# A change to a kernel

A Trainium2 kernel in raw Bass. Each change is traced through the code before it is run; then its result is given, and at the end why.

## The inputs

The reference program's inputs, by name, type and shape:

~~~text
dense_ctx: float32 [512, 16]
ids: int32 [512, 39]
tbl_0: float32 [125000, 16]
tbl_1: float32 [125000, 16]
tbl_2: float32 [1250, 16]
tbl_3: float32 [1250, 16]
tbl_4: float32 [12500, 16]
tbl_5: float32 [1000, 16]
tbl_6: float32 [1250, 16]
tbl_7: float32 [125000, 16]
tbl_8: float32 [1000, 16]
tbl_9: float32 [1000, 16]
tbl_10: float32 [1000, 16]
tbl_11: float32 [1250, 16]
tbl_12: float32 [1250, 16]
tbl_13: float32 [1250, 16]
tbl_14: float32 [1250, 16]
tbl_15: float32 [1250, 16]
tbl_16: float32 [12500, 16]
tbl_17: float32 [1000, 16]
tbl_18: float32 [12500, 16]
tbl_19: float32 [1000, 16]
tbl_20: float32 [1250, 16]
tbl_21: float32 [125000, 16]
tbl_22: float32 [125000, 16]
tbl_23: float32 [125000, 16]
tbl_24: float32 [1250, 16]
tbl_25: float32 [125000, 16]
tbl_26: float32 [125000, 16]
tbl_27: float32 [1000, 16]
tbl_28: float32 [125000, 16]
tbl_29: float32 [12500, 16]
tbl_30: float32 [12500, 16]
tbl_31: float32 [1000, 16]
tbl_32: float32 [1250, 16]
tbl_33: float32 [12500, 16]
tbl_34: float32 [12500, 16]
tbl_35: float32 [125000, 16]
tbl_36: float32 [1250, 16]
tbl_37: float32 [125000, 16]
tbl_38: float32 [1250, 16]
W_top1: float32 [400, 512]
b_top1: float32 [512]
W_top2: float32 [512, 256]
b_top2: float32 [256]
W_top3: float32 [256, 1]
L0_rec_W0: float32 [128, 1521]
L0_rec_b0: float32 [128]
L0_rec_W1: float32 [128, 4992]
L0_rec_b1: float32 [128]
L0_rec_W2: float32 [128, 4992]
L0_rec_b2: float32 [128]
~~~

## The kernel

This version passes the check below. Parts that the changes do not touch are left out, as marked.

~~~python
from contextlib import ExitStack
import concourse.bass as bass
from concourse import mybir
F32 = mybir.dt.float32
F32R = mybir.dt.float32r
I32 = mybir.dt.int32
ALU = mybir.AluOpType
ACT = mybir.ActivationFunctionType
AX = mybir.AxisListType
P = 128
BATCH, FIELDS, DIM, HID = 512, 39, 16, 128
CTX = 16
TOP1, TOP2 = 512, 256
TILE_B = P // DIM
TILES = 4
GROUP_B = TILE_B * TILES
GROUP_N = P * TILES
GROUPS = BATCH // GROUP_B
NT = GROUPS * TILES
QUARTERS = P // GROUP_B
PER_Q = -(-FIELDS // QUARTERS)
SHORT_Q = FIELDS - PER_Q * (QUARTERS - 1)
COLS = QUARTERS * PER_Q
REPS, CHUNKS = 3, 7
ROWS = REPS * FIELDS
LAST_ROWS = 2 * FIELDS
HALF = (FIELDS - 1) // 2
BANK_F = 4
BANKS = -(-FIELDS // BANK_F)
LAST_F = FIELDS - BANK_F * (BANKS - 1)
GRAM = FIELDS + 1
ACT_BANKS = (1, 2, 4, 5, 7, 8, 9)
DVE_BANKS = (0, 3, 6)
N_ACT, N_DVE = len(ACT_BANKS), len(DVE_BANKS)
ACT_RING, DVE_RING = 4, 2
RING = ACT_RING + DVE_RING
N_ACC = 2
BEGINS = DVE_BANKS[0:N_ACC]
PARTS = N_ACC * BANK_F + 1
DVE_ORDER = (("sum before", 8), ("scale", 0), ("sum before", 9), ("scale", 3), ("sum", 1), ("sum", 2),
             ("sum", 4), ("fold before", 0), ("scale", 6), ("sum", 5), ("sum", 7), ("sum", 6))
SEAM_ORDER = tuple(x for x in DVE_ORDER if x[0] != "fold before") + (("fold before", 0),)
SUM_ORDER = (1, 2, 4, 5, 7, 6, 8, 9)
N_SUM = len(SUM_ORDER)
GRAM_AT = 3
GRAM_COPY_AT = 4
GATHERS_OF_TILE = (2, 4, 4, 0)
LAYER0_SLOTS = ((0, 4), (0, 9), (1, 4), (1, 8), (2, 4), (2, 9), (3, 4))
HIGH_SLOT = (3, 4)
FIRST_LAYER0_SLOTS = ((1, 8), (2, 0), (2, 2), (2, 5), (2, 8), (3, 1), (3, 4))
FIRST_DIMS_SLOT = (0, 9)
NEXT_DIMS = 3
AGAIN_Q = 2
ROWS_D = FIELDS + AGAIN_Q * PER_Q
STORES = QUARTERS + AGAIN_Q
W2_FIRST = 5
W2_SLOTS = ((4, 6), (4, 9), (5, 6), (5, 9), (6, 9))
W2_PIECES = (0, 5, 10)
LOW_AT = 4
Z0_TILE = 1
DIMS_SLOT = (0, 2)
Z0_HIGH_SLOT = (2, 7)
WARM = 24
DIMS_TURN = 7
EARLY = 4
PLAIN = 8
SPLIT_RING = 4
CTX_AT = (0, 32, 64)
CTX_ROWS = CTX_AT[2] + CTX
H1_AT, H2_AT = 0, TOP1 // P
CTX_TURN_SLOT, CTX_COPY_SLOT = (1, 1), (1, 2)
def fields_of(m):
    return BANK_F if m < BANKS - 1 else LAST_F
def tower(nc, dense_ctx, ids, table, bases, W_top1, b_top1, W_top2, b_top2, W_top3,
          W0, b0, W1, b1, W2, b2, out):
    ctx = ExitStack()
    with ctx:
        def sb(name, shape, dt=F32):
            return ctx.enter_context(nc.sbuf_tensor(name, shape, dt))
        def pb(name):
            return ctx.enter_context(nc.psum_tensor(name, [P, 512], F32))
        def sem(name):
            return ctx.enter_context(nc.semaphore(name))
        ident = sb("ident", [P, P])
        mask = sb("mask", [P, TILE_B])
        ids_all = sb("ids_all", [P, GROUPS, PER_Q], I32)
        base = sb("base", [P, PER_Q], I32)
        idx = [sb(f"idx{u}", [P, PER_Q], I32) for u in range(2)]
# ... lines 89 to 92 left out
        x0a = sb("x0a", [P, TILES, COLS])
        x0t3 = sb("x0t3", [P, TILES, ROWS])
        x0r = sb("x0r", [ROWS, GROUP_N])
        late = sb("late", [P, CHUNKS * GROUP_N])
        x1h = [sb(f"x1h{u}", [P, GROUP_N], F32R) for u in range(2)]
        x1l = [sb(f"x1l{u}", [P, GROUP_N], F32R) for u in range(2)]
        w0t = sb("w0t", [ROWS, CHUNKS, HID])
        w1h = sb("w1h", [P, FIELDS * HID], F32R)
        w1l = sb("w1l", [P, FIELDS * HID], F32R)
        w2t = sb("w2t", [P, FIELDS, HID])
        b1c = sb("b1c", [P, HID])
        acc = [sb(f"acc{u}", [P, HID, PARTS]) for u in range(2)]
        x2 = [sb(f"x2_{u}", [P, HID]) for u in range(2)]
        bdiag = [sb(f"bdiag{u}", [P, TILE_B, GRAM]) for u in range(2)]
        spare = [sb(f"spare{i}", [P, BATCH], F32R) for i in range(8)]
        ctx_w = sb("ctx_w", [CTX_ROWS, TOP1], F32R)
        ctx_x = sb("ctx_x", [CTX_ROWS, BATCH], F32R)
        gram = sb("gram", [P, GRAM, BATCH])
        z0 = sb("z0", [P, BATCH])
        x1s = sb("x1s", [P, GROUP_B, DIM])
        b0c = sb("b0c", [P, 1])
        b2c = sb("b2c", [P, 1])
        b2s = sb("b2s", [P, 1])
        wt3 = sb("wt3", [P, TOP2 // P])
        bt1 = sb("bt1", [P, TOP1 // P])
        bt2 = sb("bt2", [P, TOP2 // P])
        dctx = sb("dctx", [P, BATCH // P, CTX_ROWS])
        yrow = x0r[0:1, :]
        flat = gram[:, :, :].rearrange("p c b -> p (c b)")
        w1raw = flat[:, 0:FIELDS * HID]
        w0raw = flat[:, 10240:10240 + FIELDS * FIELDS]
        w0sym = flat[:, 12288:12288 + CHUNKS * ROWS]
        pairs = late[0:ROWS, :].rearrange("p (c n) -> p c n", c=CHUNKS)
        wt1 = late[:, 0:3 * TOP1].rearrange("p (c n) -> p c n", c=3)
        wt2 = late[:, 3 * TOP1:3 * TOP1 + TOP1 // P * TOP2].rearrange("p (c n) -> p c n", n=TOP2)
        wt1c = late[0:CTX_ROWS, 5 * GROUP_N:6 * GROUP_N]
        wt1h, wt1l = spare[0:3], spare[3:6]
        z1_at, z2_at = (slice(k * BATCH, (k + 1) * BATCH) for k in range(SPLIT_RING - 2, SPLIT_RING))
        zh = [spare[6][:, :], w1h[:, z1_at], w1h[:, z2_at]]
        zl = [spare[7][:, :], w1l[:, z1_at], w1l[:, z2_at]]
        h1 = [gram[:, H1_AT + c, :] for c in range(TOP1 // P)]
        h2 = [gram[:, H2_AT + c, :] for c in range(TOP2 // P)]
        shifted = [flat[:, 13312 + i * TILES * ROWS:13312 + (i + 1) * TILES * ROWS].rearrange("p (t r) -> p t r", t=TILES)
                   for i in range(4)]
        w2h, w2l = w1h, w1l
        gram_h = [b[:, :] for b in x1h] + [w1h[:, i * BATCH:(i + 1) * BATCH] for i in range(SPLIT_RING - 2)]
        gram_l = [b[:, :] for b in x1l] + [w1l[:, i * BATCH:(i + 1) * BATCH] for i in range(SPLIT_RING - 2)]
        x0d = nc.dram_tensor("x0_scratch", [2, ROWS_D, GROUP_N], F32, kind="Internal").ap()
        yb = [pb(f"yb{i}") for i in range(RING)]
        ya, yd = yb[0:ACT_RING], yb[ACT_RING:RING]
        p0 = pb("p0")
        pq = pb("pq")
        ids_in = sem("ids_in")
        ids_rest = sem("ids_rest")
        idx_ready = sem("idx_ready")
# ... lines 148 to 151 left out
        w1_in = sem("w1_in")
        w2_in = [sem(f"w2_in{h}") for h in range(len(W2_PIECES) - 1)]
        w2_turned = sem("w2_turned")
        w2_back = sem("w2_back")
# ... lines 156 to 165 left out
        sp_waited = sem("sp_waited")
        x0a_in = sem("x0a_in")
        x0t_in = [sem(f"x0t_in{u}") for u in range(2)]
        x0t3_ready = sem("x0t3_ready")
        x0_turned = sem("x0_turned")
        x0r_ready = sem("x0r_ready")
        x0d_out = sem("x0d_out")
        x0r_in = sem("x0r_in")
        rolled_in = [sem(f"rolled_in{h}") for h in range(2)]
        pairs_ready = sem("pairs_ready")
        l0_early = sem("l0_early")
        l0_done = sem("l0_done")
        x1h_ready = sem("x1h_ready")
        x1l_ready = sem("x1l_ready")
        z0_ready = sem("z0_ready")
        bank_ready = sem("bank_ready")
        act_scaled = sem("act_scaled")
        dve_scaled = sem("dve_scaled")
        summed = sem("summed")
        x2_ready = sem("x2_ready")
        bdiag_ready = sem("bdiag_ready")
        gram_done = sem("gram_done")
        gram_copied = sem("gram_copied")
        w2_high = sem("w2_high")
        w2_low = sem("w2_low")
# ... lines 191 to 206 left out
        h1_ready = sem("h1_ready")
        h2_done = sem("h2_done")
        h2_ready = sem("h2_ready")
        y_done = sem("y_done")
        y_ready = sem("y_ready")
        y_out = sem("y_out")
        def y_bank(t, m):
            if m in ACT_BANKS:
                return ya[(t * N_ACT + ACT_BANKS.index(m)) % ACT_RING]
            return yd[(t * N_DVE + DVE_BANKS.index(m)) % DVE_RING]
        def sums_by(T, m):
            return T * N_SUM + SUM_ORDER.index(m) + 1
        def at_least(T, n):
            return not isinstance(T, int) or T >= n
        W_BANKS = -(-FIELDS // 4)
        W0_BANKS = -(-CHUNKS // 4)
        TURNS = W0_BANKS + W_BANKS + W2_FIRST
        def w2_columns(b0, b1):
            return slice(4 * b0 * HID, min(4 * b1, FIELDS) * HID)
        def w2_piece(b):
            return sum(b >= cut for cut in W2_PIECES[1:])
        def w2_before(T, m):
            return sum(slot < (T, m) for slot in W2_SLOTS)
        def split_weights(b):
            j = PLAIN + 4 * b
            return j * HID, min(j + 4, FIELDS) * HID
        W2_SPLITS = -(-(FIELDS - PLAIN) // 4)
        w2flat = w2t[:, :, :].rearrange("p j h -> p (j h)")
        def samples(eng, g, u, quarters):
            for h in quarters:
                eng.dma_start(embt[u * GROUP_B:(u + 1) * GROUP_B, :, h * PER_Q:(h + 1) * PER_Q],
                              embq[u][h * GROUP_B:(h + 1) * GROUP_B, :, :]).then_inc(embt_in, 16)
        def columns(eng, dst, u, done, tiles):
            for t in tiles:
                b = u * GROUP_B + t * TILE_B
                eng.dma_start(dst[:, t, :], embt[b:b + TILE_B, :, :]).then_inc(done, 16)
        block = ctx.enter_context(nc.Block())
        @block.sync
        def _(sp):
            sp.dma_start(ids_all[:, 0, :], ids[:, 0, :]).then_inc(ids_in, 16)
            sp.dma_start(ids_all[:, 1:GROUPS, :], ids[:, 1:GROUPS, :]).then_inc(ids_rest, 16)
            sp.dma_start(w0raw, W0).then_inc(w0_in, 16)
            sp.dma_start(w1raw, W1).then_inc(w1_in, 16)
# ... lines 250 to 255 left out
            def store_rows(g, u):
                if at_least(g, 3):
                    sp.wait_ge(pairs_ready, (g - 1) * CHUNKS)
                    sp.sem_inc(sp_waited, 1)
                for k in range(STORES):
                    q = k % QUARTERS
                    n = PER_Q if q < QUARTERS - 1 else SHORT_Q
                    row = q * PER_Q + k // QUARTERS * FIELDS
                    first = x0d[u, row:row + n, :]
                    dst = bass.AP(first.tensor, first.offset, [[DIM, GROUP_B], [GROUP_N, n], [1, DIM]])
                    sp.dma_start(dst, emb[u][q * GROUP_B:(q + 1) * GROUP_B, 0:n, :]).then_inc(x0d_out, 16)
            def load_rows(g, u):
                sp.wait_ge(x0d_out, g * (16 * STORES))
                sp.sem_inc(sp_waited, 1)
                sp.wait_ge(pairs_ready, g * CHUNKS)
                first = x0d[u, 0:FIELDS, :]
                sp.dma_start(x0r[0:ROWS, :], bass.AP(first.tensor, first.offset, [[0, REPS], [GROUP_N, FIELDS], [1, GROUP_N]])
                             ).then_inc(x0r_in, 16)
            def load_rolled(g, u):
                for h, (c0, c1) in enumerate(((0, EARLY), (EARLY, CHUNKS))):
                    sp.wait_ge(l0_done if h == 1 else l0_early, g)
                    for q in range(REPS):
                        n = c1 - c0 - (1 if q == REPS - 1 and c1 == CHUNKS else 0)
                        first = x0d[u, c0 + CHUNKS * q:c0 + CHUNKS * q + FIELDS, :]
                        row = first.ap[0][0]
                        src = bass.AP(first.tensor, first.offset, [[row, FIELDS], [row, n], [1, GROUP_N]])
                        sp.dma_start(pairs[q * FIELDS:(q + 1) * FIELDS, c0:c0 + n, :], src).then_inc(rolled_in[h], 16)
            def load_w2(h):
                w = w2_columns(W2_PIECES[h], W2_PIECES[h + 1])
                sp.dma_start(w2flat[:, w], W2[:, w]).then_inc(w2_in[h], 16)
            def prepare(g, u):
                sp.wait_ge(embq_ready, g + 1)
                samples(sp, g, u, range(QUARTERS))
                store_rows(g, u)
                if isinstance(g, int) and g == 2:
                    load_w2(1)
                load_rows(g, u)
                load_rolled(g, u)
            def period(g, u, more=2):
                if more > 0:
                    if at_least(g, 1):
                        sp.wait_ge(act_scaled, g * (TILES * N_ACT))
                        sp.sem_inc(sp_waited, 1)
                        sp.wait_ge(dve_scaled, g * (TILES * N_DVE))
                        sp.sem_inc(sp_waited, 1)
                        sp.wait_ge(bdiag_ready, g * TILES)
                        sp.sem_inc(sp_waited, 1)
                    sp.wait_ge(embt_in, (g + 2) * (16 * QUARTERS))
                    columns(sp, x0t[1 - u], 1 - u, x0t_in[1 - u], range(TILES))
                if more > 1:
                    prepare(g + 2, u)
            sp.wait_ge(embq_ready, 1)
            samples(sp, 0, 0, range(0, QUARTERS // 2))
            sp.wait_ge(embt_in, 16 * QUARTERS)
            columns(sp, x0a, 0, x0a_in, range(0, TILES // 2))
            columns(sp, x0t[0], 0, x0t_in[0], range(TILES))
            sp.wait_ge(gathered[1], 16 * PER_Q)
            store_rows(1, 1)
            sp.wait_ge(embq_ready, 2)
            samples(sp, 1, 1, range(QUARTERS))
            load_rows(1, 1)
            load_rolled(1, 1)
            period(0, 0)
            sp.wait_ge(consts, 10)
            for at in CTX_AT:
                sp.dma_start(dctx[:, :, at:at + CTX], dense_ctx.rearrange("(c p) n -> p c n", p=P)).then_inc(ctx_in, 16)
            period(1, 1)
            with sp.Fori(1, GROUPS // 2 - 1) as it:
                period(it * 2, 0)
                period(it * 2 + 1, 1)
            period(GROUPS - 2, 0, 1)
            sp.wait_ge(l0_done, GROUPS)
            sp.dma_start(wt1, W_top1[0:3 * P, :].rearrange("(c p) n -> p c n", p=P)).then_inc(dense_in, 16)
            sp.wait_ge(late_clear, 1)
            for at in CTX_AT:
                sp.dma_start(wt1c[at:at + CTX, :], W_top1[3 * P:3 * P + CTX, :]).then_inc(dense_in, 16)
            sp.dma_start(wt2, W_top2.rearrange("(c p) n -> p c n", p=P)).then_inc(dense_in, 16)
            sp.wait_ge(y_ready, 1)
            sp.dma_start(out.rearrange("b n -> n b"), yrow).then_inc(y_out, 16)
            sp.wait_ge(y_out, 16)
        @block.gpsimd
        def _(pool):
            def rows_of(g, u):
                pool.tensor_tensor(idx[u][:, 0:SHORT_Q], ids_all[:, g, 0:SHORT_Q] if isinstance(g, int) else
                                   ids_all[:, bass.ds(g, 1), 0:SHORT_Q].rearrange("p g i -> p (g i)"),
                                   base[:, 0:SHORT_Q], ALU.add).then_inc(idx_ready, 1)
                n = (QUARTERS - 1) * GROUP_B
                pool.tensor_tensor(idx[u][0:n, SHORT_Q:PER_Q], ids_all[0:n, g, SHORT_Q:PER_Q] if isinstance(g, int) else
                                   ids_all[0:n, bass.ds(g, 1), SHORT_Q:PER_Q].rearrange("p g i -> p (g i)"),
                                   base[0:n, SHORT_Q:PER_Q], ALU.add).then_inc(idx_ready, 1)
            def gather(u, i):
                n = P if i < SHORT_Q else (QUARTERS - 1) * GROUP_B
                pool.indirect_dma_start(emb[u][0:n, i, :], None, table[:, :],
                                        bass.IndirectOffsetOnAxis(idx[u][0:n, i:i + 1], 0)).then_inc(gathered[u], 16)
# ... lines 350 to 380 left out
            for i in range(PER_Q):
                if i < CHUNKS:
                    pool.wait_ge(pairs_ready, i + 1)
                gather(0, i)
            def spread(g, t, u):
                T = g * TILES + t
                if t == 0:
                    pool.wait_ge(x0t_in[u], (g + 2 - u) * (8 * TILES))
                if at_least(T, 2):
                    pool.wait_ge(gram_done, T - 1)
                pool.tensor_tensor(bdiag[t % 2][:, :, 0:FIELDS],
                                   mask[:, :, None].to_broadcast([P, TILE_B, FIELDS]),
                                   x0t[u][:, t, None, 0:FIELDS].to_broadcast([P, TILE_B, FIELDS]),
                                   ALU.mult).then_inc(bdiag_ready, 1)
            def sum_dims(g, u):
                steps = DIM.bit_length() - 1
                pool.wait_ge(x1l_ready, g + 1)
                pool.tensor_tensor(x1s[:, :, :], x1h[u][:, :].bitcast(F32).rearrange("p (b d) -> p b d", d=DIM),
                                   x1l[u][:, :].bitcast(F32).rearrange("p (b d) -> p b d", d=DIM), ALU.add).then_inc(z0_part, 1)
                for k in range(1, steps):
                    n = DIM >> k
                    pool.wait_ge(z0_part, g * steps + k)
                    pool.tensor_tensor(x1s[:, :, 0:n], x1s[:, :, 0:n], x1s[:, :, n:2 * n], ALU.add).then_inc(z0_part, 1)
                pool.wait_ge(z0_part, (g + 1) * steps)
                pool.tensor_tensor(z0[:, bass.ds(g * GROUP_B, GROUP_B)], x1s[:, :, 0], x1s[:, :, 1], ALU.add).then_inc(z0_ready, 1)
            def pair_chunk(g, c):
                rows = ROWS if c < CHUNKS - 1 else LAST_ROWS
                if c == 0:
                    pool.wait_ge(x0r_in, g * 16)
                if c in (0, EARLY):
                    pool.wait_ge(rolled_in[c // EARLY], g * (16 * REPS))
                pool.tensor_tensor(pairs[0:rows, c, :], pairs[0:rows, c, :], x0r[0:rows, :],
                                   ALU.mult).then_inc(pairs_ready, 1)
            def period(g, u, after):
                todo = list(range(PER_Q)) if after > 2 else []
                for t in range(TILES):
                    if t == 0 and after > 2:
                        pool.wait_ge(embq_ready, g + 2)
                        pool.wait_ge(x0d_out, (g + 1) * (16 * STORES))
                        rows_of(g + 3, 1 - u)
                        pool.wait_ge(idx_ready, 2 * (g + 4))
                    spread(g, t, u)
                    if t == Z0_TILE:
                        sum_dims(g, u)
                    for i in range(GATHERS_OF_TILE[t]):
                        if todo:
                            gather(1 - u, todo.pop(0))
                    if t == 0 and after > 0:
                        for c in range(EARLY, CHUNKS):
                            pair_chunk(g + 1, c)
                    if t == TILES - 1 and after > 1:
                        for c in range(EARLY):
                            pair_chunk(g + 2, c)
            for c in range(EARLY):
                pair_chunk(1, c)
            period(0, 0, 3)
            with pool.Fori(0, GROUPS // 2 - 2) as it:
                period(it * 2 + 1, 1, 3)
                period(it * 2 + 2, 0, 3)
            period(GROUPS - 3, 1, 2)
            period(GROUPS - 2, 0, 1)
            pool.wait_ge(l0_done, GROUPS)
            pool.memset(wt1c, 0.0).then_inc(late_clear, 1)
            def split_dense(t):
                if t == 0:
                    pool.wait_ge(dense_in, 16 * 5)
                    for c in range(3):
                        pool.tensor_copy(wt1h[c][:, :], wt1[:, c, :]).then_inc(dense_split, 1)
                if t == 1:
                    pool.wait_ge(dense_split, 3)
                    for c in range(3):
                        pool.tensor_tensor(wt1l[c][:, :], wt1[:, c, :], wt1h[c][:, :].bitcast(F32),
                                           ALU.subtract).then_inc(dense_split, 1)
                if t == 2:
                    low = slice(CTX_AT[2], CTX_AT[2] + CTX)
                    pool.wait_ge(late_clear, 1)
                    pool.tensor_copy(ctx_w[:, :], wt1c).then_inc(dense_split, 1)
                    pool.wait_ge(dense_split, 7)
                    pool.tensor_tensor(ctx_w[low, :], wt1c[low, :], ctx_w[low, :].bitcast(F32), ALU.subtract).then_inc(dense_split, 1)
                    pool.wait_ge(dense_split, 8)
            for t in range(TILES):
# ... lines 462 to 465 left out
            pool.wait_ge(z_high, 1)
            pool.tensor_tensor(zl[0], z0[:, :], zh[0].bitcast(F32), ALU.subtract).then_inc(z_low, 1)
            for b in range(W2_SPLITS):
                lo, hi = split_weights(b)
                pool.wait_ge(w2_high, b + 1)
                pool.tensor_tensor(w2l[:, lo:hi], w2flat[:, lo:hi], w2h[:, lo:hi].bitcast(F32),
                                   ALU.subtract).then_inc(w2_low, 1)
            pool.wait_ge(z_high, 2)
            pool.tensor_tensor(zl[1], gram[:, FIELDS, :], zh[1].bitcast(F32), ALU.subtract).then_inc(z_low, 1)
        @block.scalar
        def _(act):
# ... lines 477 to 482 left out
            def copy_weights(n):
                act.wait_ge(w_turned, n + 1)
                if n < W0_BANKS:
                    for i in range(4 * n, min(4 * n + 4, CHUNKS)):
                        rows = ROWS if i < CHUNKS - 1 else LAST_ROWS
                        op = act.activation(w0t[0:rows, i, :], yb[n % RING][0:rows, (i % 4) * HID:(i % 4 + 1) * HID], ACT.Copy)
                    op.then_inc(w_hi, 1)
                else:
                    j = 4 * (n - W0_BANKS)
                    w = min(4, FIELDS - j) * HID
                    act.activation(w1h[:, j * HID:j * HID + w], yb[n % RING][:, 0:w], ACT.Copy).then_inc(w_hi, 1)
            def copy_fields():
                act.wait_ge(x0_turned, 1)
                act.activation(x0r[:, :], pq[0:ROWS, :], ACT.Copy).then_inc(x0r_ready, 1)
            def dims_outside(g, half_g, u):
                act.wait_ge(gathered[u], (half_g + 1) * (16 * PER_Q))
                if at_least(g, 2):
                    act.wait_ge(embt_in, (g - 1) * (16 * QUARTERS))
                act.activation(embq[u][:, :, :], emb[u][:, :, :].rearrange("p i d -> p d i"),
                               ACT.Copy).then_inc(embq_ready, 1)
            def three_times():
                act.wait_ge(x0a_in, 16 * TILES)
                act.activation(x0t3[:, :, :].rearrange("p t (r j) -> p t r j", r=REPS),
                               x0a[:, :, None, 0:FIELDS].to_broadcast([P, TILES, REPS, FIELDS]),
                               ACT.Copy).then_inc(x0t3_ready, 1)
            def shift_fields(c):
                reps = REPS if c < CHUNKS - 1 else REPS - 1
                first = x0t3[:, :, c:c + FIELDS]
                rows, tiles, cols = first.ap
                if c == 0:
                    act.wait_ge(x0t3_ready, 1)
                if c >= len(shifted):
                    act.wait_ge(shifted_turned, c - len(shifted) + 1)
                act.activation(shifted[c % len(shifted)][:, :, 0:reps * FIELDS].rearrange("p t (r j) -> p t r j", r=reps),
                               bass.AP(first.tensor, first.offset, [rows, tiles, [CHUNKS, reps], cols]),
                               ACT.Copy).then_inc(shifted_ready, 1)
            def copy_w2(b):
                w = w2_columns(b, b + 1)
                act.wait_ge(w2_turned, b - W2_FIRST + 1)
                act.activation(w2flat[:, w], pq[:, 0:w.stop - w.start], ACT.Copy).then_inc(w2_back, 1)
            def high_part(g, u):
                act.wait_ge(l0_done, g + 1)
                if at_least(g, 2):
                    act.wait_ge(bank_ready, (g - 1) * (TILES * BANKS))
                act.activation(x1h[u][:, :], p0[:, :], ACT.Identity, bias=b0c[:, :]).then_inc(x1h_ready, 1)
            def copy_gram(T):
                act.wait_ge(gram_done, T + 1)
                act.activation(gram[:, :, bass.ds(T * TILE_B, TILE_B)],
                               pq[:, 0:TILE_B * GRAM].rearrange("p (b c) -> p c b", c=GRAM),
                               ACT.Copy).then_inc(gram_copied, 1)
            def scale(g, t, u, m):
                T = g * TILES + t
                if t == 0 and m == ACT_BANKS[0]:
                    act.wait_ge(x0t_in[u], (g + 2 - u) * (8 * TILES))
                act.wait_ge(bank_ready, T * BANKS + m + 1)
                y = y_bank(t, m)
                for i in range(fields_of(m)):
                    j = BANK_F * m + i
                    part = y[:, i * HID:(i + 1) * HID]
                    op = act.activation(part, part, ACT.Copy, scale=x0t[u][:, t, j:j + 1])
                op.then_inc(act_scaled, 1)
            def period(g, half_g, u, more):
                for t in range(TILES):
                    T = g * TILES + t
                    for m in range(BANKS):
                        if m in ACT_BANKS:
                            scale(g, t, u, m)
                        if more > 0 and (t, m) == HIGH_SLOT:
                            high_part(g + 1, 1 - u)
                        first = isinstance(g, int) and g == 0
                        if more > 1 and (t, m) == (FIRST_DIMS_SLOT if first else DIMS_SLOT):
                            dims_outside(g + 2, half_g + 1, u)
                        for b, (Tb, mb) in enumerate(W2_SLOTS):
                            if isinstance(g, int) and (Tb + (mb + 1) // BANKS, (mb + 1) % BANKS) == (T, m):
                                copy_w2(W2_FIRST + b)
                        if more == 0 and (t, m) == CTX_COPY_SLOT:
                            act.wait_ge(ctx_turned, 1)
                            act.activation(ctx_x[:, :], p0[0:CTX_ROWS, :], ACT.Copy).then_inc(ctx_high, 1)
                        if more == 0 and (t, m) == Z0_HIGH_SLOT:
                            act.wait_ge(z0_ready, GROUPS)
                            act.activation(zh[0], z0[:, :], ACT.Copy).then_inc(z_high, 1)
                        if m == GRAM_COPY_AT and at_least(T, 2):
                            copy_gram(T - 2)
            for n in range(W0_BANKS):
# ... lines 567 to 582 left out
            act.wait_ge(small_in, 16 * 5)
            act.activation(b2s[:, :], b2c[:, :], ACT.Copy, scale=float(DIM)).then_inc(bias_ready, 1)
            act.wait_ge(b1_in, 16)
            for u in range(2):
                act.activation(acc[u][:, :, PARTS - 1], b1c[:, :], ACT.Copy).then_inc(bias_ready, 1)
            high_part(0, 0)
            period(0, 0, 0, 2)
# ... lines 590 to 595 left out
            def w2_high_part(b):
                lo, hi = split_weights(b)
                if b == 0:
                    act.wait_ge(bank_ready, NT * BANKS)
                act.activation(w2h[:, lo:hi], w2flat[:, lo:hi], ACT.Copy).then_inc(w2_high, 1)
            def gram_high_part(i):
                r = i % SPLIT_RING
                if i == 0:
                    act.wait_ge(gram_copied, NT)
                if i >= SPLIT_RING:
                    act.wait_ge(gram_used, i - SPLIT_RING + 1)
                act.activation(gram_h[r], gram[:, PLAIN + i, :], ACT.Copy).then_inc(gram_high, 1)
            copy_gram(NT - 2)
            for b in range(W2_SPLITS // 2):
                w2_high_part(b)
            copy_gram(NT - 1)
            for i in range(FIELDS - PLAIN):
# ... lines 613 to 615 left out
                if i == 2 * SPLIT_RING:
                    act.activation(zh[1], gram[:, FIELDS, :], ACT.Copy).then_inc(z_high, 1)
            act.wait_ge(z2_done, 1)
            act.activation(zh[2], p0[:, :], ACT.Identity, bias=b2s[:, :]).then_inc(z_high, 1)
            for c in range(TOP1 // P):
                act.wait_ge(h1_done, c + 1)
# ... lines 622 to 625 left out
            act.wait_ge(y_done, 1)
            act.activation(yrow, p0[0:1, :], ACT.Copy).then_inc(y_ready, 1)
        @block.vector
        def _(dve):
            dve.wait_ge(w0_in, 16)
            step = FIELDS + 1
            def cut(at, n):
                return w0raw[:, at:at + step * (n - 1) + 1:step]
            for s in range(HALF + 1):
# ... lines 635 to 638 left out
                else:
                    dve.tensor_tensor(w0sym[:, at:at + n], cut(s, n), cut(FIELDS * s, n), ALU.add).then_inc(w0_sym, 1)
                    dve.tensor_tensor(w0sym[:, at + n:at + FIELDS], cut(step * n + s - FIELDS, s),
                                      cut(step * n + FIELDS * (s - FIELDS), s), ALU.add).then_inc(w0_sym, 1)
            def low_weights(n):
                j = 4 * ((n - W0_BANKS) % W_BANKS)
                w = min(4, FIELDS - j) * HID
                dve.wait_ge(w_turned, n + 1)
                if n >= W0_BANKS + W_BANKS:
                    dve.tensor_copy(w2flat[:, j * HID:j * HID + w], yb[n % RING][:, 0:w]).then_inc(w_lo, 1)
                    return
                dve.wait_ge(w_hi, n + 1)
                dve.tensor_tensor(w1l[:, j * HID:j * HID + w], yb[n % RING][:, 0:w],
                                  w1h[:, j * HID:j * HID + w].bitcast(F32), ALU.subtract).then_inc(w_lo, 1)
            def low_part(g, u):
                dve.wait_ge(x1h_ready, g + 1)
                dve.scalar_tensor_tensor(out=x1l[u][:, :], in0=p0[:, :], scalar=b0c[:, :],
                                         in1=x1h[u][:, :].bitcast(F32), op0=ALU.add,
                                         op1=ALU.subtract).then_inc(x1l_ready, 1)
            def parts(y, n):
                return y[:, 0:n * HID].rearrange("p (j h) -> p h j", h=HID)
            def scale(g, t, u, m):
                T = g * TILES + t
                if t == 0 and m == DVE_BANKS[0]:
                    dve.wait_ge(x0t_in[u], (g + 2 - u) * (8 * TILES))
                dve.wait_ge(bank_ready, T * BANKS + m + 1)
                y = y_bank(t, m)
                if m in BEGINS:
                    if m == BEGINS[0] and at_least(T, 2):
                        dve.wait_ge(x2_ready, T - 1)
                    at = BANK_F * BEGINS.index(m)
                    dve.tensor_tensor(acc[t % 2][:, :, at:at + BANK_F], parts(y, BANK_F),
                                      x0t[u][:, t, None, BANK_F * m:BANK_F * (m + 1)].to_broadcast([P, HID, BANK_F]),
                                      ALU.mult).then_inc(dve_scaled, 1)
                    return
                y = y[:, :].rearrange("p (j h) -> p j h", h=HID)
                dve.tensor_tensor(y, y, x0t[u][:, t, BANK_F * m:BANK_F * (m + 1), None].to_broadcast([P, BANK_F, HID]),
                                  ALU.mult).then_inc(dve_scaled, 1)
            def add_bank(T, t, m):
# ... lines 678 to 683 left out
                if m in ACT_BANKS:
                    dve.wait_ge(act_scaled, T * N_ACT + ACT_BANKS.index(m) + 1)
                else:
                    dve.wait_ge(dve_scaled, T * N_DVE + DVE_BANKS.index(m) + 1)
                at = BANK_F * (k % N_ACC)
                part = acc[t % 2][:, :, at:at + n]
                dve.tensor_tensor(part, part, parts(y_bank(t, m), n), ALU.add).then_inc(summed, 1)
            def fold(T, t):
                dve.wait_ge(summed, (T + 1) * N_SUM)
                if at_least(T, 2):
                    dve.wait_ge(gram_done, T - 1)
                dve.tensor_reduce(x2[t % 2][:, :], acc[t % 2][:, :, :], AX.X, ALU.add).then_inc(x2_ready, 1)
            def period(g, u, more):
                for t in range(TILES):
                    T = g * TILES + t
                    for kind, m in SEAM_ORDER if t == TILES - 1 and more else DVE_ORDER:
                        if kind == "scale":
                            scale(g, t, u, m)
                        elif kind == "sum":
                            add_bank(T, t, m)
                        elif at_least(T, 1):
                            if kind == "sum before":
                                add_bank(T - 1, (t + TILES - 1) % TILES, m)
                            else:
                                fold(T - 1, (t + TILES - 1) % TILES)
                        if more and t == TILES - 1 and (kind, m) == ("sum", LOW_AT):
                            low_part(g + 1, 1 - u)
                        if not more and t == 1 and (kind, m) == ("sum", LOW_AT):
                            low = slice(CTX_AT[1], CTX_AT[1] + CTX)
                            dve.wait_ge(ctx_high, 1)
                            dve.tensor_tensor(ctx_x[low, :], p0[low, :], ctx_x[low, :].bitcast(F32),
                                              ALU.subtract).then_inc(ctx_low, 1)
            for n in range(W0_BANKS, TURNS):
                low_weights(n)
            dve.wait_ge(x0r_ready, 1)
            for c in range(CHUNKS):
                rows = ROWS if c < CHUNKS - 1 else LAST_ROWS
                dve.wait_ge(shifted_turned, c + 1)
                dve.tensor_tensor(pairs[0:rows, c, :], yb[(TURNS + c) % RING][0:rows, :], x0r[0:rows, :],
                                  ALU.mult).then_inc(pairs_ready, 1)
            low_part(0, 0)
            dve.wait_ge(bias_ready, 3)
# ... lines 726 to 736 left out
            for i in range(FIELDS - PLAIN):
# ... lines 738 to 741 left out
                dve.tensor_tensor(gram_l[r], gram[:, PLAIN + i, :], gram_h[r].bitcast(F32),
                                  ALU.subtract).then_inc(gram_low, 1)
            dve.wait_ge(z_high, 3)
            dve.scalar_tensor_tensor(out=zl[2], in0=p0[:, :], scalar=b2s[:, :], in1=zh[2].bitcast(F32),
                                     op0=ALU.add, op1=ALU.subtract).then_inc(z2_low, 1)
        @block.tensor
        def _(pe):
            pe.wait_ge(consts, 9)
            pe.wait_ge(w0_sym, 2 * HALF + 1)
            def wait_bank(n):
                if n < W0_BANKS + RING:
                    if n >= RING:
                        pe.wait_ge(w_hi, n - RING + 1)
                else:
                    pe.wait_ge(w_lo, n - RING - W0_BANKS + 1)
# ... lines 757 to 775 left out
            def turn_fields():
                pe.wait_ge(x0t3_ready, 1)
                for t in range(TILES):
                    op = pe.transpose(pq[0:ROWS, t * P:(t + 1) * P], x0t3[:, t, :], ident[:, :])
                op.then_inc(x0_turned, 1)
            def turn_shifted(c):
                rows = ROWS if c < CHUNKS - 1 else LAST_ROWS
                y = yb[(TURNS + c) % RING]
                pe.wait_ge(shifted_ready, c + 1)
                if c < RING:
                    pe.wait_ge(w_lo, TURNS + c - RING - W0_BANKS + 1)
                else:
                    pe.wait_ge(pairs_ready, c - RING + 1)
                for t in range(TILES):
                    op = pe.transpose(y[0:rows, t * P:(t + 1) * P], shifted[c % len(shifted)][:, t, 0:rows], ident[:, :])
                op.then_inc(shifted_turned, 1)
            def turn_w2(T, m, b):
                pe.wait_ge(w2_in[w2_piece(b)], 16)
                pe.wait_ge(gram_copied, T - 1 if m >= GRAM_AT else T - 2)
                if b > W2_FIRST:
                    pe.wait_ge(w2_back, b - W2_FIRST)
                for j in range(4 * b, min(4 * b + 4, FIELDS)):
                    op = pe.transpose(pq[:, (j % 4) * HID:(j % 4 + 1) * HID], w2t[:, j, :], ident[:, :])
                op.then_inc(w2_turned, 1)
            def layer0(g, c):
                if c == 0 and at_least(g, 1):
                    pe.wait_ge(x1h_ready, g)
                    pe.wait_ge(x1l_ready, g)
                rows = ROWS if c < CHUNKS - 1 else LAST_ROWS
                pe.wait_ge(pairs_ready, g * CHUNKS + c + 1)
                op = pe.matmul(p0[:, :], w0t[0:rows, c, :], pairs[0:rows, c, :],
                               start=(c == 0), stop=(c == CHUNKS - 1))
                if c == EARLY - 1:
                    op.then_inc(l0_early, 1)
                if c == CHUNKS - 1:
                    op.then_inc(l0_done, 1)
            def gram_product(T, p):
                pe.wait_ge(x2_ready, T + 1)
                pe.wait_ge(bdiag_ready, T + 1)
                if at_least(T, 1):
                    pe.wait_ge(gram_copied, T)
                pe.matmul(pq[:, 0:TILE_B * GRAM], x2[p][:, :], bdiag[p][:, :, :].rearrange("p b c -> p (b c)"),
                          start=True, stop=True).then_inc(gram_done, 1)
            def bank_free(T, m):
                if m in BEGINS:
                    pe.wait_ge(dve_scaled, T * N_DVE + BEGINS.index(m) + 1)
                else:
                    pe.wait_ge(summed, sums_by(T, m))
            def layer1_bank(g, t, u, m, low=None):
                T = g * TILES + t
# ... lines 826 to 840 left out
                pe.matmul(y[:, 0:w], lo, w1h[:, at:at + w], start=False,
                          stop=True).then_inc(bank_ready, 1)
            def period(g, u, more):
                pe.wait_ge(x1h_ready, g + 1)
                for t in range(TILES):
                    T = g * TILES + t
                    for m in range(BANKS):
                        layer1_bank(g, t, u, m, g + 1 if (t, m) == (0, 0) else None)
                        if m == GRAM_AT and isinstance(T, int) and T < 2 * TILES and w2_before(T, m):
                            pe.wait_ge(w2_back, w2_before(T, m))
                        if m == GRAM_AT and at_least(T, 2):
                            gram_product(T - 2, t % 2)
                        if (t, m) == CTX_TURN_SLOT and more == 0:
                            pe.wait_ge(ctx_in, 16 * 3)
                            pe.wait_ge(x1l_ready, GROUPS)
                            for c in range(BATCH // P):
                                op = pe.transpose(p0[0:CTX_ROWS, c * P:(c + 1) * P], dctx[:, c, :], ident[:, :])
                            op.then_inc(ctx_turned, 1)
                        first = isinstance(g, int) and g == 0
                        slots = FIRST_LAYER0_SLOTS if first else LAYER0_SLOTS
                        if (t, m) in slots and more > 0:
                            layer0(g + 1, slots.index((t, m)))
                        if isinstance(g, int) and (T, m) in W2_SLOTS:
                            turn_w2(T, m, W2_FIRST + W2_SLOTS.index((T, m)))
# ... lines 865 to 886 left out
            def layer2_plain(h):
                cols = slice(h * BATCH // 2, (h + 1) * BATCH // 2)
                for j in range(PLAIN):
                    pe.matmul(p0[:, cols], w2t[:, j, :], gram[:, j, cols], start=(h == 0 and j == 0), stop=False)
# ... lines 891 to 893 left out
            def first_terms(c):
                cols = slice(c * P, (c + 1) * P)
                pe.matmul(yb[c][:, :], wt1h[0][:, cols], zh[0], start=True, stop=False)
                pe.matmul(yb[c][:, :], wt1l[0][:, cols], zh[0], start=False, stop=False)
                pe.matmul(yb[c][:, :], wt1h[0][:, cols], zl[0], start=False, stop=False)
                pe.matmul(yb[c][:, :], ctx_w[:, cols], ctx_x[:, :], start=False, stop=False)
# ... lines 900 to 934 left out
            for c in range(TOP1 // P):
                pe.matmul(yb[c][:, :], wt1h[2][:, c * P:(c + 1) * P], zl[2], start=False,
                          stop=True).then_inc(h1_done, 1)
            for c in range(TOP1 // P):
                pe.wait_ge(h1_ready, c + 1)
# ... lines 940 to 948 left out
_REST = ["W_top1", "b_top1", "W_top2", "b_top2", "W_top3", "L0_rec_W0", "L0_rec_b0",
         "L0_rec_W1", "L0_rec_b1", "L0_rec_W2", "L0_rec_b2"]
def kernel(**inputs):
# ... lines 952 to 969 left out
    for name in ["dense_ctx", "ids", "table", "bases"] + _REST:
        a = _np.ascontiguousarray(laid[name] if name in laid else inputs[name])
        arrays[f"in_{name}_dram"] = a
        aps[name] = nc.dram_tensor(f"in_{name}_dram", a.shape, _mybir.dt.from_np(a.dtype),
                                   kind="ExternalInput").ap()
    out = nc.dram_tensor("out_0_dram", (BATCH, 1), _mybir.dt.float32, kind="ExternalOutput").ap()
# ... lines 976 to 979 left out
~~~

## The check

Each version is built for the chip and then run in the instruction-level simulator with its race detector on. The run must end, and the outputs must be finite and agree with the reference within bounds. A version can fail by a data race, a semaphore race, a deadlock, NaN or inf, wrong values, a read of memory that it has not written, or a refusal by the build. The simulator fills memory that was never written with NaN and refuses most reads of bytes that still belong to an earlier tile.

## Change 1, to the kernel above

~~~diff
--- before.py
+++ after.py
@@ -63,6 +63,11 @@
 WARM = 24
 DIMS_TURN = 7
 EARLY = 4
+THREE = (5,)
+STACKED = CHUNKS - 1
+SPLIT = THREE + (STACKED,)
+ACT_HIGH = {5: (1, 7), 6: (1, 9)}
+FIRST_SPLIT = 2
 PLAIN = 8
 SPLIT_RING = 4
 CTX_AT = (0, 32, 64)
@@ -105,8 +110,8 @@
         x2 = [sb(f"x2_{u}", [P, HID]) for u in range(2)]
         bdiag = [sb(f"bdiag{u}", [P, TILE_B, GRAM]) for u in range(2)]
         spare = [sb(f"spare{i}", [P, BATCH], F32R) for i in range(8)]
-        ctx_w = sb("ctx_w", [CTX_ROWS, TOP1], F32R)
-        ctx_x = sb("ctx_x", [CTX_ROWS, BATCH], F32R)
+        ctx_wide = sb("ctx_wide", [P, TOP1], F32R)
+        ctx_tall = sb("ctx_tall", [P, BATCH], F32R)
         gram = sb("gram", [P, GRAM, BATCH])
         z0 = sb("z0", [P, BATCH])
         x1s = sb("x1s", [P, GROUP_B, DIM])
@@ -132,6 +137,13 @@
         zl = [spare[7][:, :], w1l[:, z1_at], w1l[:, z2_at]]
         h1 = [gram[:, H1_AT + c, :] for c in range(TOP1 // P)]
         h2 = [gram[:, H2_AT + c, :] for c in range(TOP2 // P)]
+        ctx_w = ctx_wide[0:CTX_ROWS, :]
+        ctx_x = ctx_tall[0:CTX_ROWS, :]
+        w0h = ctx_wide[:, :].rearrange("p (i h) -> p i h", h=HID)
+        w0l = ctx_tall[:, :].rearrange("p (i h) -> p i h", h=HID)
+        pair_h = [spare[2 * i] for i in range(len(SPLIT))]
+        pair_l = [spare[2 * i + 1] for i in range(len(SPLIT))]
+        low_tmp = spare[0]
         shifted = [flat[:, 13312 + i * TILES * ROWS:13312 + (i + 1) * TILES * ROWS].rearrange("p (t r) -> p t r", t=TILES)
                    for i in range(4)]
         w2h, w2l = w1h, w1l
@@ -175,6 +187,13 @@
         pairs_ready = sem("pairs_ready")
         l0_early = sem("l0_early")
         l0_done = sem("l0_done")
+        w0_high = sem("w0_high")
+        w0_low = sem("w0_low")
+        w0_stacked = sem("w0_stacked")
+        pair_high = sem("pair_high")
+        pair_high_by_pool = sem("pair_high_by_pool")
+        pair_low = sem("pair_low")
+        pair_stacked = sem("pair_stacked")
         x1h_ready = sem("x1h_ready")
         x1l_ready = sem("x1l_ready")
         z0_ready = sem("z0_ready")
@@ -216,6 +235,13 @@
             return yd[(t * N_DVE + DVE_BANKS.index(m)) % DVE_RING]
         def sums_by(T, m):
             return T * N_SUM + SUM_ORDER.index(m) + 1
+        ACT_SPLIT = tuple(c for c in SPLIT if c in ACT_HIGH)
+        POOL_SPLIT = tuple(c for c in SPLIT if c not in ACT_HIGH)
+        def highs(g, c):
+            by = ACT_SPLIT if c in ACT_SPLIT else POOL_SPLIT
+            return (g - FIRST_SPLIT) * len(by) + by.index(c) + 1
+        def lows(g, c):
+            return (g - FIRST_SPLIT) * len(SPLIT) + SPLIT.index(c) + 1
         def at_least(T, n):
             return not isinstance(T, int) or T >= n
         W_BANKS = -(-FIELDS // 4)
@@ -271,8 +297,20 @@
                 first = x0d[u, 0:FIELDS, :]
                 sp.dma_start(x0r[0:ROWS, :], bass.AP(first.tensor, first.offset, [[0, REPS], [GROUP_N, FIELDS], [1, GROUP_N]])
                              ).then_inc(x0r_in, 16)
+            def stack_pairs(g):
+                i = SPLIT.index(STACKED)
+                sp.wait_ge(pair_low, lows(g, STACKED))
+                sp.dma_start(pair_h[i][LAST_ROWS:ROWS, :].bitcast(F32), pair_h[i][0:FIELDS, :].bitcast(F32)).then_inc(pair_stacked, 16)
+                sp.dma_start(pair_l[i][LAST_ROWS:ROWS, :].bitcast(F32), pair_h[i][FIELDS:LAST_ROWS, :].bitcast(F32)).then_inc(pair_stacked, 16)
+            def stack_weights():
+                i = SPLIT.index(STACKED)
+                sp.wait_ge(w0_low, len(SPLIT))
+                sp.dma_start(w0h[LAST_ROWS:ROWS, i, :].bitcast(F32), low_tmp[0:FIELDS, 0:HID].bitcast(F32)).then_inc(w0_stacked, 16)
+                sp.dma_start(w0l[LAST_ROWS:ROWS, i, :].bitcast(F32), low_tmp[FIELDS:LAST_ROWS, 0:HID].bitcast(F32)).then_inc(w0_stacked, 16)
             def load_rolled(g, u):
                 for h, (c0, c1) in enumerate(((0, EARLY), (EARLY, CHUNKS))):
+                    if h == 1 and at_least(g, FIRST_SPLIT + 1):
+                        stack_pairs(g - 1)
                     sp.wait_ge(l0_done if h == 1 else l0_early, g)
                     for q in range(REPS):
                         n = c1 - c0 - (1 if q == REPS - 1 and c1 == CHUNKS else 0)
@@ -316,6 +354,7 @@
             load_rows(1, 1)
             load_rolled(1, 1)
             period(0, 0)
+            stack_weights()
             sp.wait_ge(consts, 10)
             for at in CTX_AT:
                 sp.dma_start(dctx[:, :, at:at + CTX], dense_ctx.rearrange("(c p) n -> p c n", p=P)).then_inc(ctx_in, 16)
@@ -324,6 +363,7 @@
                 period(it * 2, 0)
                 period(it * 2 + 1, 1)
             period(GROUPS - 2, 0, 1)
+            stack_pairs(GROUPS - 1)
             sp.wait_ge(l0_done, GROUPS)
             sp.dma_start(wt1, W_top1[0:3 * P, :].rearrange("(c p) n -> p c n", p=P)).then_inc(dense_in, 16)
             sp.wait_ge(late_clear, 1)
@@ -411,6 +451,25 @@
                     pool.wait_ge(rolled_in[c // EARLY], g * (16 * REPS))
                 pool.tensor_tensor(pairs[0:rows, c, :], pairs[0:rows, c, :], x0r[0:rows, :],
                                    ALU.mult).then_inc(pairs_ready, 1)
+            def low_weights():
+                for i, c in enumerate(SPLIT):
+                    rows = ROWS if c < CHUNKS - 1 else LAST_ROWS
+                    dst = w0l[0:rows, i, :] if c != STACKED else low_tmp[0:rows, 0:HID]
+                    pool.wait_ge(w0_high, i + 1)
+                    pool.tensor_tensor(dst, w0t[0:rows, c, :], w0h[0:rows, i, :].bitcast(F32), ALU.subtract).then_inc(w0_low, 1)
+            def low_pairs(g, c):
+                if not at_least(g, FIRST_SPLIT):
+                    return
+                rows = ROWS if c < CHUNKS - 1 else LAST_ROWS
+                h, l = pair_h[SPLIT.index(c)], pair_l[SPLIT.index(c)]
+                if c in ACT_SPLIT:
+                    pool.wait_ge(pair_high, highs(g, c))
+                else:
+                    pool.wait_ge(pairs_ready, g * CHUNKS + c + 1)
+                    pool.tensor_copy(h[0:rows, :], pairs[0:rows, c, :]).then_inc(pair_high_by_pool, 1)
+                    pool.wait_ge(pair_high_by_pool, highs(g, c))
+                pool.tensor_tensor(l[0:rows, :], pairs[0:rows, c, :], h[0:rows, :].bitcast(F32),
+                                   ALU.subtract).then_inc(pair_low, 1)
             def period(g, u, after):
                 todo = list(range(PER_Q)) if after > 2 else []
                 for t in range(TILES):
@@ -426,11 +485,19 @@
                         if todo:
                             gather(1 - u, todo.pop(0))
                     if t == 0 and after > 0:
+                        for c in SPLIT:
+                            if c < EARLY:
+                                low_pairs(g + 1, c)
                         for c in range(EARLY, CHUNKS):
                             pair_chunk(g + 1, c)
+                    if t == 1 and after > 0:
+                        for c in SPLIT:
+                            if c >= EARLY:
+                                low_pairs(g + 1, c)
                     if t == TILES - 1 and after > 1:
                         for c in range(EARLY):
                             pair_chunk(g + 2, c)
+            low_weights()
             for c in range(EARLY):
                 pair_chunk(1, c)
             period(0, 0, 3)
@@ -530,6 +597,17 @@
                 act.activation(gram[:, :, bass.ds(T * TILE_B, TILE_B)],
                                pq[:, 0:TILE_B * GRAM].rearrange("p (b c) -> p c b", c=GRAM),
                                ACT.Copy).then_inc(gram_copied, 1)
+            def high_weights():
+                for i, c in enumerate(SPLIT):
+                    rows = ROWS if c < CHUNKS - 1 else LAST_ROWS
+                    op = act.activation(w0h[0:rows, i, :], w0t[0:rows, c, :], ACT.Copy)
+                    if c == STACKED:
+                        op = act.activation(w0l[0:rows, i, :], w0t[0:rows, c, :], ACT.Copy)
+                    op.then_inc(w0_high, 1)
+            def high_pairs(g, c):
+                rows = ROWS if c < CHUNKS - 1 else LAST_ROWS
+                act.wait_ge(pairs_ready, g * CHUNKS + c + 1)
+                act.activation(pair_h[SPLIT.index(c)][0:rows, :], pairs[0:rows, c, :], ACT.Copy).then_inc(pair_high, 1)
             def scale(g, t, u, m):
                 T = g * TILES + t
                 if t == 0 and m == ACT_BANKS[0]:
@@ -547,6 +625,11 @@
                     for m in range(BANKS):
                         if m in ACT_BANKS:
                             scale(g, t, u, m)
+                        if g == 0 and (t, m) == (0, 5):
+                            high_weights()
+                        for c in ACT_SPLIT:
+                            if more > 0 and g + 1 >= FIRST_SPLIT and (t, m) == ACT_HIGH[c]:
+                                high_pairs(g + 1, c)
                         if more > 0 and (t, m) == HIGH_SLOT:
                             high_part(g + 1, 1 - u)
                         first = isinstance(g, int) and g == 0
@@ -802,9 +885,32 @@
                     pe.wait_ge(x1h_ready, g)
                     pe.wait_ge(x1l_ready, g)
                 rows = ROWS if c < CHUNKS - 1 else LAST_ROWS
-                pe.wait_ge(pairs_ready, g * CHUNKS + c + 1)
-                op = pe.matmul(p0[:, :], w0t[0:rows, c, :], pairs[0:rows, c, :],
-                               start=(c == 0), stop=(c == CHUNKS - 1))
+                if c in SPLIT and at_least(g, FIRST_SPLIT):
+                    i = SPLIT.index(c)
+                    h, l = pair_h[i][0:ROWS, :], pair_l[i][0:ROWS, :]
+                    wh, wl = w0h[0:ROWS, i, :], w0l[0:ROWS, i, :]
+                    if isinstance(g, int) and g == FIRST_SPLIT:
+                        if c == SPLIT[0]:
+                            pe.wait_ge(w0_low, len(SPLIT))
+                        if c == STACKED:
+                            pe.wait_ge(w0_stacked, 16 * 2)
+                    if c == STACKED:
+                        pe.wait_ge(pair_stacked, (g - FIRST_SPLIT + 1) * (16 * 2))
+                        pe.matmul(p0[:, :], wh, h, start=False, stop=False)
+                        op = pe.matmul(p0[:, :], wl, l, start=False, stop=True)
+                    else:
+                        if c in ACT_SPLIT:
+                            pe.wait_ge(pair_high, highs(g, c))
+                        else:
+                            pe.wait_ge(pair_high_by_pool, highs(g, c))
+                        pe.matmul(p0[:, :], wh, h, start=False, stop=False)
+                        pe.matmul(p0[:, :], wl, h, start=False, stop=False)
+                        pe.wait_ge(pair_low, lows(g, c))
+                        op = pe.matmul(p0[:, :], wh, l, start=False, stop=False)
+                else:
+                    pe.wait_ge(pairs_ready, g * CHUNKS + c + 1)
+                    op = pe.matmul(p0[:, :], w0t[0:rows, c, :], pairs[0:rows, c, :],
+                                   start=(c == 0), stop=(c == CHUNKS - 1))
                 if c == EARLY - 1:
                     op.then_inc(l0_early, 1)
                 if c == CHUNKS - 1:
~~~

### Trace

1. The diff in order.
 - Constants: `THREE`, `STACKED`=6, `SPLIT`=(5,6), `ACT_HIGH`={5:(1,7), 6:(1,9)}, `FIRST_SPLIT`=2.
 - `ctx_w`/`ctx_x` become the first 80 partitions of `ctx_wide`/`ctx_tall`. `w0h`/`w0l` view those two buffers as 4 blocks of 128.
 - `pair_h`=[spare0, spare2], `pair_l`=[spare1, spare3], `low_tmp`=spare0.
 - Seven semaphores, plus `highs` and `lows`.
 - SP: `stack_pairs`, called in `load_rolled` and at the tail; `stack_weights` after `period(0, 0)`.
 - Pool: `low_weights` before `pair_chunk(1, c)`; `low_pairs` at t=1 (its t=0 call is empty, since 5 and 6 are not below EARLY).
 - ACT: `high_weights` at group 0 (0,5); `high_pairs` at (1,7) and (1,9).
 - PE: for g>=2, chunks 5 and 6 use the split operands into `p0`.

2. Space and shapes. A `[80,512]` and a `[128,512]` fp32 tensor both take 2048 bytes per partition, so SBUF does not grow. FIELDS=39, ROWS=117, LAST_ROWS=78, GROUPS=16. The DMA copies move 39 partitions to 39 partitions: 78:117 from 0:39, and 78:117 from 39:78. Pool and ACT operands here start at partition 0 and lie in SBUF, which both may access.

3. Is the stacked arithmetic right? For chunk 6, `w0h` holds high weights in rows 0:78 and low weights 0:39 in rows 78:117; `pair_h` has high pairs in 0:78 and a copy of 0:39 in 78:117. Thus `wh`·`h` gives high·high plus low·high for the first 39 rows. `w0l` holds high weights in 0:78 (ACT's second copy) and low weights 39:78 in 78:117, while `pair_l` has low pairs and high pairs 39:78. The second product gives high·low plus the rest of low·high. All three terms are present. Chunk 5 has three matmuls. Chunk 0 keeps `start=True` and only chunk 6 has `stop=True`, so the values agree.

4. Counts. `POOL_SPLIT` is empty, because 5 and 6 are both keys of `ACT_HIGH`. `highs(2,5)`=1, `highs(2,6)`=2, `highs(15,6)`=28; `lows` is the same. ACT emits two per group in order 5, 6, and so does Pool. `stack_pairs` runs for g=2 (in `prepare(3)`) through 14 (in `prepare(15)`), then 15 at the tail: 14 calls of 32, and PE's wait at g=15 is 14*32=448. They match.

5. Could Pool's early `low_weights` deadlock? It waits `w0_high` from ACT at group 0 (0,5). ACT there needs `bank_ready` up to bank 5 and `x0t_in[0]`. In the printed lines PE reaches bank 5 without a group 1 pair: the first slot is (1,8). The group 2 gathers, which ACT needs at (0,9), are issued in the Pool loop ahead. `layer1_bank` is partly left out, but no printed line returns to Pool. No cycle appears.

6. Could SP's new wait deadlock? `prepare(3)` passes `l0_early`>=3 at PE period 1 (1,8), then waits `pair_low`>=2. Pool supplies that at t=1 of its period 1, after ACT's (1,7) and (1,9), none of which awaits SP's later work. PE blocks only at (3,4). The tail call at g=15 has Pool `period(14)` t=1 as its source. These clear.

7. Is `pairs` safe, now that PE no longer reads chunks 5 and 6? `load_rolled` h=1 waits `l0_done`>=g. PE's group g-1 passed `pair_low` for chunk 5 and `pair_stacked` for chunk 6, which SP issued only after `pair_low` for chunk 6, and each low follows its high. Both readers are finished by then.

8. Are `pair_h`/`pair_l` reused safely between groups? ACT writing `pair_h` for g+1 at (1,7) has passed `bank_ready` of that period, and PE's `layer0(g)` comes before those banks in program order. That `layer0` waited on `pair_low` and `pair_stacked`. Pool's next low write waits on that ACT's `pair_high`. Ordered from group 3 on.

9. The first use of spare0 as `pair_h[0]` differs: the earlier tenant is `low_tmp`. Its writer is Pool (`low_weights`, i=1). Its readers are two DMAs:
 `sp.dma_start(w0h[LAST_ROWS:ROWS, i, :].bitcast(F32), low_tmp[0:FIELDS, 0:HID]...).then_inc(w0_stacked, 16)` and its pair.
 The next writer is ACT in period 1 at (1,7): `act.activation(pair_h[...][0:rows, :], pairs[0:rows, c, :], ...)` with c=5, covering spare0 rows 0:117, all 512 columns. Does anything put the DMA reads before that write?

10. Completion of those DMAs shows through `w0_stacked`, per the Trainium skill on DMA: data is known to have moved when the full completion count arrives. The printed waiter is one: PE, `if c == STACKED: pe.wait_ge(w0_stacked, 16 * 2)` at g=2, in period 1 slot (3,4). ACT's write sits at (1,7), about 17 banks earlier, so that wait cannot cover it.

11. Does even the issue order help? ACT's own wait is `pairs_ready`>=2*7+5+1=20. Pool makes count 20 in period 1 t=0 after `rolled_in[1]`>=96, whose DMAs SP issued inside `prepare(2)`, which belongs to `period(0, 0)`. `stack_weights()` stands after that call. So the chain leaves SP before the reads are even issued. Others on ACT in period 1 before (1,7): `x0t_in[1]` (columns in `period(0,0)`, before `prepare`), `dims_outside(3)` with `gathered[1]` and `embt_in`>=2*64 (samples 0 and 1), `copy_gram` with `gram_done`, `copy_w2` with `w2_turned` (its `load_w2(1)` is in `prepare(2)`), and `bank_ready`. Pool's period 1 needs `x0d_out`>=2*96, from stores of groups 1 and 2, also earlier. None passes through anything SP does after `stack_weights`.

12. Therefore the two reads of `low_tmp` and the ACT write of spare0 overlap in rows 0:78, columns 0:128, with nothing between them. In time the DMAs probably finish long before, since SP reaches them soon after `layer0(1)` ends at period 0 (3,4); a checker of ordering still sees two unordered accesses.

13. Remaining places. `ctx_x` overwrites `w0l` in period 15 after `ctx_turned`, past `layer0(15)`; Pool's `ctx_w` and `wt1h` writes follow its `l0_done`>=16 wait. Both close. `g + 1 >= FIRST_SPLIT` in ACT's period has no `isinstance` guard; ACT's loop calls are in left-out lines, and whether `g` is a loop value there is not shown, so nothing rests on it.

14. Weighing: arithmetic, counts and steady-state reuse hold. The one fault is spare0's handover from `low_tmp` to `pair_h[0]`, present on every schedule as a missing edge. The forecast is that the race detector reports the DMA read against the ACT write; a build refusal over the loop comparison is a lesser possibility.

Verdict before the run: it fails with a data race (chance of passing: 10 in 100).

### Result

The version failed with a data race.

~~~text
RaceCondition: Single-core race (core 0)
WRITE(spare0) without proper synchronization with prior op READ(spare0) that updates w0_stacked to 16, but this WRITE only waited on w0_stacked >= 0. The prior op is SDMA packets on HWDGE queue of SP (qSPDynamicHW) engines 0,1,2,3,4,5,6,7,8,9,10,11,12 (#55 on engine 0).
Prior Instruction I-124 :  SP DMACopy wait:S[w0_low]>=2 out=[dt.float32@ctx_wide_set+40064:[[512, 39], [1, 128]]] in=[dt.float32@spare0_set:[[512, 39], [1, 128]]] queue=qSPDynamicHW mode=Copy oob_is_err=True cce_op=AluOpType.bypass single_packet=False ant_dge_precooked=False  update:S[w0_stacked]+=16
Current Instruction I-1182 : ACT Activation wait:S[pairs_ready]>=20 out=[dt.float32r@spare0_set:[[512, 117], [1, 512]]] in=[dt.float32@late_set+2560:[[3584, 117], [1, 512]], 0, 1, 0] func=ActivationFunctionType.Copy  update:S[pair_high]++1
~~~

## Trying a fix

Steps 9 to 12 found this: READ(spare0) is I-124, the `low_tmp` DMA; WRITE(spare0) is I-1182, ACT's chunk 5 at `pairs_ready`>=20. The last line of `low_tmp = spare[0]`'s reuse needs both DMAs complete, so ACT must wait for `w0_stacked`>=32.

~~~diff
--- before.py
+++ after.py
@@ -607,4 +607,6 @@
             def high_pairs(g, c):
                 rows = ROWS if c < CHUNKS - 1 else LAST_ROWS
+                if c == SPLIT[0]:
+                    act.wait_ge(w0_stacked, 16 * 2)
                 act.wait_ge(pairs_ready, g * CHUNKS + c + 1)
                 act.activation(pair_h[SPLIT.index(c)][0:rows, :], pairs[0:rows, c, :], ACT.Copy).then_inc(pair_high, 1)
~~~

The full count of 32 orders both reads of `low_tmp` before ACT writes spare0. No cycle appears: `pairs_ready`>=20 already needs SP's `prepare(2)`, and `stack_weights` then waits only for Pool's early `w0_low`. The count never falls, so repeating the wait in later groups is harmless. Other reuses of the spares pass through PE's waits. A second fault in left-out lines or the unguarded loop comparisons remains possible, but seems unlikely. Chance of passing: 85 in 100.

The patched version passed the check.

The run confirms that ACT's wait for `w0_stacked` >= 32 closes the race, and the check found no other fault behind it; the patched version was not run on a chip. The patch cures the fault and keeps the whole change. It gives up only the overlap of that write with the two reads; from group 3 on the wait is already met. The cause's "The last line of `low_tmp = spare[0]`'s reuse" names no line: the access to hold back is ACT's first write of `pair_h[0]`.

## Why change 1 failed

The rule, from the Trainium skill's DMA page: a DMA is known to be finished only at its full semaphore count. Before the change the printed lines gave spare0 one tenant, `wt1h[0]`, written after Pool's `l0_done` wait, so no handover was needed. A chip has no such order either: a late DMA would copy pair data into the weight rows; the timing margin makes that unlikely (not run).

The trace in hindsight. The forecast was right. Steps 9 to 11 decided it: the two tenants of spare0, the lone late waiter, and the wait of 20.

Step 6 is false in "PE blocks only at (3,4)". `LAYER0_SLOTS` puts chunk 5 at (2,9), where PE also waits on `pair_high` and `pair_low`, and at g=2 on `w0_low`. No cycle follows, since their sources precede that slot.

The open doubt of step 13, about `g + 1 >= FIRST_SPLIT` on a loop value, is settled as far as the check goes: the build went through, since the first run reached the race detector, and the patched version keeps the line and passes. Steps 5 and 13 touched left-out lines, and the verdict rested on neither.

To carry over. When a temporary borrows a buffer that another engine will fill later, find the wait through which that later writer learns that the DMA reading the temporary has reached its full count; a wait on an earlier DMA of the same queue does not serve.
